# A change to a kernel

A Trainium2 kernel in raw Bass. Each change is traced through the code before it is run; then its result is given, and at the end why.

## The inputs

From the reference program:

~~~python
kernel_name = 'mk_seq_postln_d1_jaxref_r8_72d564'
_drawn_inputs = setup_inputs
def setup_inputs(seed: int=0):
    np.random.seed(seed)
    _w = jnp.asarray
    def _L0_attn_setup():
        import jax, jax.numpy as jnp
        import numpy as np
        EMBED_DIM = 256
        NUM_HEADS = 16
        HEAD_DIM = EMBED_DIM // NUM_HEADS
        BASE = 10000.0
        def rotate_half(x):
            half = x.shape[-1] // 2
            x1, x2 = (x[..., :half], x[..., half:])
            return jnp.concatenate([-x2, x1], axis=-1)
        def apply_rope(x, base=BASE):
            S, Dh = (x.shape[-2], x.shape[-1])
            inv_freq = 1.0 / base ** (jnp.arange(0, Dh, 2, dtype=jnp.float32) / Dh)
            t = jnp.arange(S, dtype=jnp.float32)
            freqs = jnp.einsum('i,j->ij', t, inv_freq)
            emb = jnp.concatenate([freqs, freqs], axis=-1)
            return x * jnp.cos(emb) + rotate_half(x) * jnp.sin(emb)
        key = jax.random.key(seed)
        ks = jax.random.split(key, 9)
        B, S, D = (2, 256, EMBED_DIM)
        xavier = lambda k, shape: jax.random.uniform(k, shape, jnp.float32, -1.0, 1.0) * float(np.sqrt(6.0 / (shape[0] + shape[1])))
        return {'x': jax.random.normal(ks[0], (B, S, D), jnp.float32), 'q_w': xavier(ks[1], (D, D)), 'k_w': xavier(ks[2], (D, D)), 'v_w': xavier(ks[3], (D, D)), 'q_b': jnp.zeros((D,), jnp.float32), 'k_b': jnp.zeros((D,), jnp.float32), 'v_b': jnp.zeros((D,), jnp.float32), 'out_w': xavier(ks[4], (D, D)), 'out_b': jnp.zeros((D,), jnp.float32)}
    _L0_attn_in = _L0_attn_setup()
    def _L0_ffn_setup():
        import jax, jax.numpy as jnp
        import numpy as np
        B, S, H, E, I, TOPK = (1, 128, 256, 16, 128, 2)
        SCALE = 1.0
        key = jax.random.key(seed)
        k0, k1, k2, k3 = jax.random.split(key, 4)
        hidden_states = jax.random.normal(k0, (B, S, H), dtype=jnp.float32)
        gate_w = jax.random.normal(k1, (E, H), dtype=jnp.float32) * 0.02
        gate_up_proj = jax.random.normal(k2, (E, H, 2 * I), dtype=jnp.float32) / np.sqrt(H)
        down_proj = jax.random.normal(k3, (E, I, H), dtype=jnp.float32) / np.sqrt(I)
        return {'hidden_states': hidden_states, 'gate_w': gate_w, 'gate_up_proj': gate_up_proj, 'down_proj': down_proj}
    _L0_ffn_in = _L0_ffn_setup()
    _d = {'L0_attn_x': _L0_attn_in['x'], 'L0_attn_q_w': _L0_attn_in['q_w'], 'L0_attn_k_w': _L0_attn_in['k_w'], 'L0_attn_v_w': _L0_attn_in['v_w'], 'L0_attn_q_b': _L0_attn_in['q_b'], 'L0_attn_k_b': _L0_attn_in['k_b'], 'L0_attn_v_b': _L0_attn_in['v_b'], 'L0_attn_out_w': _L0_attn_in['out_w'], 'L0_attn_out_b': _L0_attn_in['out_b'], 'L0_ffn_gate_w': _L0_ffn_in['gate_w'], 'L0_ffn_gate_up_proj': _L0_ffn_in['gate_up_proj'], 'L0_ffn_down_proj': _L0_ffn_in['down_proj']}
    _x0 = _d['L0_attn_x']
    _d['L0_attn_x'] = jax.random.normal(jax.random.fold_in(jax.random.key(seed), 1), (16, 256, 256), dtype=_x0.dtype)
    del _x0
    return _d
def setup_inputs(seed=0):
    import zlib
    import numpy as np
    out = dict(_drawn_inputs(seed))
    spreads = {'L0_attn_q_b': (0.0, 0.1),
     'L0_attn_k_b': (0.0, 0.1),
     'L0_attn_v_b': (0.0, 0.1),
     'L0_attn_out_b': (0.0, 0.1)}
    factors = {}
    for name, (base, spread) in spreads.items():
        noise = np.random.default_rng([zlib.crc32(name.encode()), seed]).standard_normal(out[name].shape)
        drawn = base * np.exp(spread * noise) if base else spread * noise
        out[name] = jnp.asarray(drawn.astype(out[name].dtype))
    for name, factor in factors.items():
        out[name] = (out[name] * factor).astype(out[name].dtype)
    return out
~~~

## The kernel

This version passes the check below. Parts that the changes do not touch are left out, as marked.

~~~python
from contextlib import ExitStack
import concourse.bass as bass
import numpy as np
from concourse import mybir
ALU = mybir.AluOpType
ACT = mybir.ActivationFunctionType
AX = mybir.AxisListType
F32 = mybir.dt.float32
BF16 = mybir.dt.bfloat16
F16 = mybir.dt.float16
I32 = mybir.dt.int32
U32 = mybir.dt.uint32
P = 128
B, S, D = 16, 256, 256
H, DH = 16, 16
E, I, TOPK = 16, 128, 2
TOK = B * S
TILES = TOK // P
KC = D // P
ST = S // P
EPS = 1e-5
# ... lines 22 to 24 left out
CAP = TOK + P
DEAD = NBLK - TOK * TOPK // P
SLOTS = E * CAP + DEAD * P
ROW = D + 2
GT = 4
GROUPS = TILES // GT
WARM_UP = 8
QROWS = 6 * DH
# ... lines 33 to 39 stand in the diff
NCONST = _at
UNITS = [
# ... lines 42 to 49 stand in the diff
]
NAMES = [u[1] for u in UNITS]
LAG = {u[1]: u[2] for u in UNITS}
BANK = {name: n % 2 for n, name in enumerate(NAMES)}
MAXLAG = 6
ITERATIONS = B + MAXLAG
ROUTE_STEPS = 6
def runs(i, lag):
    return 0 <= i - lag < B
def build(nc, x, xT, wqkT, wvT, woT, gateT, bqk, bv, bo, gup, down, const, pads, out):
# ... lines 60 to 62 left out
    xs_dram = nc.dram_tensor("xs_dram", (SLOTS, ROW), F32).ap()
    ys_dram = nc.dram_tensor("ys_dram", (TOK * TOPK + (E + DEAD) * P, D), F32).ap()
    ys_t = ys_dram[0:TOK * TOPK].rearrange("(t p k) d -> p t (k d)", p=P, k=TOPK)
    with ExitStack() as ctx:
        def sb(name, shape, dt=F32):
            return ctx.enter_context(nc.sbuf_tensor(name, shape, dt))
        def sem(name):
            return ctx.enter_context(nc.semaphore(name))
        cst = sb("cst", [P, NCONST])
# ... lines 72 to 78 stand in the diff
        wqk = sb("wqk", [P, KC, 2 * D])
# ... lines 80 to 97 stand in the diff
        max_twice = sb("max_twice", [P, ST, 2, 16])
        max_hi = sb("max_hi", [16, 2, S], BF16)
        mT = sb("mT", [16, 2, S], BF16)
        probs = sb("probs", [P, 4, 4, S])
        outT = sb("outT", [P, 2, 4, S])
# ... lines 103 to 107 left out
        moments = sb("moments", [P, ST, 2])
        vareps = sb("vareps", [P, ST])
        rstd = sb("rstd", [P, ST])
        shift = sb("shift", [P, ST])
        x1 = sb("x1", [P, TILES, ROW])
# ... lines 113 to 121 left out
        slot_i = sb("slot_i", [P, TILES, TOPK], I32)
# ... lines 123 to 125 left out
        wgu = sb("wgu", [P, KC, E, 2 * I])
        late = stacks[:].rearrange("p a b c h t -> p (a b c h t)").bitcast(F32)
        wgu_flat = wgu[:].rearrange("p c e f -> p c (e f)")
        wdn_flat = late[:, 0:E * D]
        wdn = wdn_flat.rearrange("p (e h) -> p e h", e=E)
        answers = [flat.rearrange("p (g a n) -> p g a n", g=GROUPS // 2, a=GT)
# ... lines 132 to 138 stand in the diff
        xgT = V_f[:, 0:2 * D].rearrange("p (u c t) -> p u c t", u=2, c=KC)
        sg = V_f[:, 2 * D:2 * D + 2 * I].rearrange("p (u i) -> p u i", u=2)
        inter = V_f[:, 2 * D + 2 * I:2 * D + 4 * I].rearrange("p (u i) -> p u i", u=2)
        interT = V_f[:, 2 * D + 4 * I:2 * D + 6 * I].rearrange("p (u t) -> p u t", u=2)
# ... lines 143 to 158 left out
        ps_score = ctx.enter_context(nc.psum_tensor("ps_score", [P, 2, 4, S], F32))
        ps_max = ctx.enter_context(nc.psum_tensor("ps_max", [P, 2, ST, S], F32))
        ps_unit = ctx.enter_context(nc.psum_tensor("ps_unit", [P, 2, 512], F32))
        s_const, s_wqk, s_w, s_experts = (sem("const_loaded"), sem("qk_weights_loaded"), sem("weights_loaded"),
                                          sem("experts_loaded"))
        s_setup, s_setup_pool = sem("setup_vector"), sem("setup_pool")
        s_xqk = [sem(f"xT_qk_loaded{u}") for u in range(2)]
        s_xv = [sem(f"xT_v_loaded{u}") for u in range(2)]
        s_xn = [sem(f"xn_loaded{u}") for u in range(2)]
        s_stack = [sem(f"stack_half_loaded{u}") for u in range(2)]
        s_mrows = [sem(f"max_rows_loaded{g}") for g in range(2)]
        filled = {n: sem(f"filled_{n}") for n in NAMES}
        emptied = {n: sem(f"emptied_{n}") for n in NAMES}
        s_score, s_exp = sem("score_pair_filled"), sem("exp_pair_done")
# ... lines 173 to 179 stand in the diff
        s_first = sem("first_expert_noted")
        s_route, s_chosen, s_running = sem("route_step"), sem("experts_chosen"), sem("running_sums")
        s_slot, s_scat = sem("slots_known"), sem("rows_placed")
        s_count, s_table, s_turned = sem("counts_filled"), sem("block_table_step"), sem("block_table_turned")
        s_of, s_answer = sem("experts_spread"), sem("answer_rows_known")
        s_pad, s_padded, s_be = sem("pad_rows_known"), sem("pad_rows_written"), sem("block_table_ready")
        s_weight = sem("top_weights_step")
        s_xg = [sem(f"rows_loaded{u}") for u in range(8)]
        s_xt, s_xte = sem("block_xT_filled"), sem("block_xT_emptied")
        s_gu, s_sg, s_in = sem("gate_up_filled"), sem("gate_silu_done"), sem("inter_done")
        s_it, s_ite = sem("interT_filled"), sem("interT_emptied")
        s_y, s_ye = sem("block_y_filled"), sem("block_y_emptied")
        s_ys = [sem(f"block_y_written{u}") for u in range(4)]
        s_yt = [sem(f"answers_loaded{g}") for g in range(GROUPS)]
        s_warm = sem("silu_table_loaded")
        s_zi, s_zn = sem("z_var_inverted"), sem("z_newton_step")
        s_z, s_zs, s_zm, s_zv, s_zr, s_o = (sem("z_step"), sem("z_stats"), sem("z_moments"), sem("z_var_eps"),
                                            sem("z_rstd"), sem("out_done"))
        s_out = [sem(f"out_written{u}") for u in range(2)]
        def unit(name, dt=F32):
            bank = ps_unit[:, BANK[name], :]
            return bank if dt == F32 else bank.bitcast(dt)
        def wait_bank(pe, i, name):
            n = NAMES.index(name)
            for back in range(1, len(UNITS) * (MAXLAG + 2)):
                m = n - back
                turn = i + (m // len(UNITS))
# ... lines 207 to 213 stand in the diff
        def was_emptied(engine, i, name):
# ... lines 215 to 252 stand in the diff
        def _(sp):
            sp.dma_start(xT_qk[:, 0], xT_c[:, :, 0:S]).then_inc(s_xqk[0], 16)
            sp.dma_start(wqk[:], wqkT.rearrange("(c p) n -> p c n", p=P)).then_inc(s_wqk, 16)
            sp.dma_start(bqk_sb[:], bqk).then_inc(s_wqk, 16)
            sp.dma_start(cst[:], const).then_inc(s_const, 16)
            for dst, src in ((wv[:], wvT.rearrange("(c p) n -> p c n", p=P)),
# ... lines 259 to 271 stand in the diff
                    if i >= 1:
                        sp.wait_ge(filled["qk1"], i)
                    sp.dma_start(xT_qk[:, 1 - u], xT_c[:, :, (i + 1) * S:(i + 2) * S]).then_inc(s_xqk[1 - u], 16)
                if runs(i, 1):
                    if i >= 3:
                        sp.wait_ge(filled["vv"], i - 2)
                    sp.dma_start(xT_v[:, 1 - u], xT_c[:, :, (i - 1) * S:i * S]).then_inc(s_xv[1 - u], 16)
                if runs(i, 3):
                    if i >= 5:
                        sp.wait_ge(s_xb, i - 4)
                    sp.dma_start(xn[:, 1 - u], x_t[:, (i - 3) * ST:(i - 2) * ST, :]).then_inc(s_xn[1 - u], 16)
                if i == 2:
                    sp.dma_start(xs_dram[E * CAP:, :], pads[E * P:, :]).then_inc(s_padded, 16)
                for n, at in enumerate(WGU_AT):
                    if at == i:
                        chunk, e = n // 2, (n % 2) * (E // 2)
                        sp.dma_start(wgu[:, chunk, e:e + E // 2],
# ... lines 289 to 303 stand in the diff
            sp.wait_ge(s_pad, 1)
            for e in range(0, E, 2):
                at = sp.value_load(pad_i[0:1, e:e + 1], min_val=0, max_val=E * CAP)
                sp.dma_start(xs_dram[bass.ds(at, P), :], pads[e * P:(e + 1) * P, :]).then_inc(s_padded, 16)
            def load(b, u8, first):
                at = sp.value_load(tab_i[0:1, 1, bass.ds(b, 1)], min_val=0, max_val=SLOTS - P)
# ... lines 310 to 312 left out
                sp.dma_start(xg[:, u8, :], xs_dram[bass.ds(at, P), :]).then_inc(s_xg[u8], 16)
            sp.wait_ge(s_be, 1)
            sp.wait_ge(s_padded, 16 * (E + 1))
            sp.wait_ge(s_scat, 16 * TOPK * TILES)
# ... lines 317 to 336 left out
        def _(pool):
            pool.memset(half_neg[:], -0.5).then_inc(s_setup_pool, 1)
            pool.memset(V[:], 0.0).then_inc(s_setup_pool, 1)
            pool.wait_ge(s_setup_pool, 2)
# ... lines 341 to 347 stand in the diff
                for t in range(ST):
                    n = ST * b + t
# ... lines 350 to 392 stand in the diff
                apart(pool)
                pool.indirect_dma_start(out=ys_dram,
                                        out_offset=bass.IndirectOffsetOnAxis(ap=answer_i[:, u4:u4 + 1], axis=0),
                                        in_=yb[:, u4, :], in_offset=None).then_inc(s_ys[u4], 16)
# ... lines 397 to 400 left out
        def _(act):
            def empty(i, name, dst, src):
                is_filled(act, i, name)
                nc.scalar.copy(dst, src).then_inc(emptied[name], 1)
            def exp(b, pair):
                slot = pair % 4
                act.wait_ge(s_score, 8 * b + pair + 1)
                if pair >= 4:
                    act.wait_ge(filled[f"pv{(pair - 4) // 2}"], b + 1)
# ... lines 410 to 415 stand in the diff
                    nc.scalar.activation(x1[:, ST * b + t, 0:D], y[:, t, :], ACT.Identity, scale=rstd[:, t:t + 1],
                                         bias=shift[:, t:t + 1]).then_inc(s_x1, 1)
            def maxima_twice(b, g):
                act.wait_ge(s_red, 16 * b + 8 * g + 8)
                nc.scalar.copy(max_twice[:, :, g].rearrange("p t (l h) -> p t l h", l=2),
                               negmax[:, :, g].unsqueeze(2).to_broadcast([P, ST, 2, 8])).then_inc(s_twice, 1)
            def first_expert(b):
                act.wait_ge(s_route, ROUTE_STEPS * b + 5)
                nc.scalar.copy(x1[:, ST * b:ST * b + ST, D + 1], best_i[:, :, 0]).then_inc(s_first, 1)
            for i in range(ITERATIONS):
                u = i % 2
                for step in range(8):
# ... lines 428 to 434 left out
                    for s, name, ulag in UNITS:
                        if s != step or not runs(i, ulag):
                            continue
                        if name[:2] == "pv":
                            g = int(name[2])
                            if i >= 5:
                                act.wait_ge(filled["tr1"], i - 4)
                            empty(i, name, outT[:, 1 - u, g, :], unit(name)[:, 0:S])
                        elif name[:2] == "mt":
                            g = int(name[2])
                            is_filled(act, i, name)
                            nc.scalar.copy(max_hi[:, g, :], unit(name)[0:16, 0:S]).then_inc(s_mhi, 1)
                            was_emptied(act, i, name)
                            act.dma_start(stacks[QROWS:SROWS, (u + ulag) % 2, 0, g],
                                          mT[:, g, :]).then_inc(s_mrows[g], 16)
                        elif name == "vv":
# ... lines 451 to 462 stand in the diff
                            empty(i, name, x1T[:], unit(name).rearrange("p (c t) -> p c t", c=KC))
                        elif name == "lg":
                            b = i - ulag
                            is_filled(act, i, name)
                            if b >= 1:
# ... lines 468 to 474 stand in the diff
            nc.scalar.activation(sg[:, 0, 0:1], half_neg[:, 0:1], ACT.Silu).then_inc(s_warm, 1)
            act.wait_ge(s_warm, 1)
            act.wait_ge(s_pad, 1)
            for e in range(1, E, 2):
                at = act.value_load(pad_i[0:1, e:e + 1], min_val=0, max_val=E * CAP)
                act.dma_start(xs_dram[bass.ds(at, P), :], pads[e * P:(e + 1) * P, :]).then_inc(s_padded, 16)
            def xT_out(b, u):
# ... lines 482 to 484 left out
                nc.scalar.copy(xgT[:, u].rearrange("p c t -> p (c t)"), ps_score[:, 0, 2 * u, :]).then_inc(s_xte, 1)
# ... lines 486 to 507 left out
        def _(dve):
            V_ = nc.vector
            V_.memset(ones16[:], 1.0).then_inc(s_setup, 1)
            pair = float(np.array([0x3F803F80], np.uint32).view(np.float32)[0])
# ... lines 512 to 518 stand in the diff
            dve.wait_ge(s_setup_pool, 4)
            def reduce_head(b, h):
                dve.wait_ge(s_max, 16 * b + h + 1)
                if b >= 1 and h % 8 == 0:
                    dve.wait_ge(s_twice, 2 * (b - 1) + h // 8 + 1)
                V_.tensor_reduce(negmax[:, :, h // 8, h % 8], ps_max[:, h % 2], X, ALU.max, negate=True).then_inc(s_red, 1)
            def unit_out(i, u, name):
# ... lines 526 to 535 stand in the diff
                    if b >= 1:
                        dve.wait_ge(s_mrows[g], 16 * b)
                    V_.scalar_tensor_tensor(out=mT[:, g, :], in0=max_hi[:, g, :], scalar=c("lower")[0:16, :],
                                            in1=unit(name)[0:16, 0:S], op0=ALU.mult, op1=ALU.add).then_inc(emptied[name], 1)
                elif name[:2] == "tr":
                    t = int(name[2])
                    sums = unit(name).rearrange("p (h j) -> p h j", j=32)
                    V_.reciprocal(inv[:, t, :], sums[:, :, DH:DH + 1].rearrange("p h j -> p (h j)")).then_inc(s_inv, 1)
                    dve.wait_ge(s_inv, ST * b + t + 1)
                    V_.tensor_tensor(attn[:, t].rearrange("p (h d) -> p h d", h=H), sums[:, :, 0:DH],
                                     inv[:, t, :].unsqueeze(2).to_broadcast([P, H, DH]), ALU.mult).then_inc(emptied[name], 1)
                elif name == "op":
                    dve.wait_ge(s_xb, b + 1)
                    if b >= 1:
                        dve.wait_ge(s_x1, ST * b)
                    V_.tensor_tensor(y[:], unit(name).rearrange("p (t d) -> p t d", t=ST), xb[:],
                                     ALU.add).then_inc(emptied[name], 1)
# ... lines 553 to 564 left out
            def route(b, n):
                at = ROUTE_STEPS * b
# ... lines 567 to 581 left out
                    V_.tensor_tensor(picked[:], c("expert").unsqueeze(1).unsqueeze(1).to_broadcast([P, ST, TOPK, E]),
                                     best_i[:, :, 0:TOPK].unsqueeze(3).to_broadcast([P, ST, TOPK, E]),
                                     ALU.is_equal).then_inc(s_route, 1)
                elif n == 7:
                    dve.wait_ge(s_route, at + 6)
                    if b >= 2:
                        dve.wait_ge(filled["ps"], b - 1)
                        dve.wait_ge(s_running, ST * (b - 1) + 1)
                    V_.tensor_tensor(chosen16[:, b % 2], picked[:, :, 0], picked[:, :, 1], ALU.add).then_inc(s_chosen, 1)
            for i in range(ITERATIONS):
                u = i % 2
                if i == 1:
                    dve.wait_ge(s_bias, 1)
                    V_.tensor_tensor(bo_sb[:], ps_max[:, 0, 0, :], bo_sb[:], ALU.add).then_inc(s_bo, 1)
                for step in range(8):
                    units = [name for s, name, lag in UNITS if s == step and runs(i, lag)]
                    for n in range(max(2, len(units))):
                        if n < 2 and runs(i, 2):
                            reduce_head(i - 2, 2 * step + n)
                        if n < 2 and runs(i, 5):
# ... lines 602 to 609 stand in the diff
                ins.then_inc(s_table, 1)
                dve.wait_ge(s_table, table_steps[0])
            dve.wait_ge(s_count, 1)
            V_.tensor_copy(pad_i[:], ps_max[0:1, 0, 0, 0:E]).then_inc(s_pad, 1)
            done(V_.tensor_tensor(blocks_i[:, 0], ps_max[:, 0, 0, 0:E], c("base"), ALU.subtract))
# ... lines 615 to 627 left out
            done(V_.tensor_scalar(turn16[:], c("ident"), tab_f[:, 4:5], None, ALU.mult))
# ... lines 629 to 704 left out
            def final(g):
                u = g % 2
                dve.wait_ge(s_zr, g + 1)
                root, var, half = z_rs[:, u], z_var[:, u], z_inv[:, u]
# ... lines 709 to 725 left out
        def _(pe):
            T = nc.tensor
            ident = c("ident")
            def scores(b, pair, par):
# ... lines 730 to 733 left out
                for n in range(2):
                    head = 2 * pair + n
                    for kt in range(ST):
                        mm = T.matmul(ps_score[:, pair % 2, 2 * n + kt, :],
                                      stacks[0:SROWS, par, 1, head // 8, head % 8, kt * P:(kt + 1) * P],
                                      stacks[0:SROWS, par, 0, head // 8, head % 8, :], start=True, stop=True)
                mm.then_inc(s_score, 1)
            def max_scores(b, head, par):
                if head % 8 == 0:
                    pe.wait_ge(s_stack[head // 8], 16 * STACK_DMAS * (b + 1))
                if 16 * b + head >= 2:
                    pe.wait_ge(s_red, 16 * b + head - 1)
                for qt in range(ST):
                    mm = T.matmul(ps_max[:, head % 2, qt, :],
                                  stacks[0:QROWS, par, 0, head // 8, head % 8, qt * P:(qt + 1) * P],
                                  stacks[0:QROWS, par, 1, head // 8, head % 8, :], start=True, stop=True)
                mm.then_inc(s_max, 1)
            def fill(i, name):
                b = i - LAG[name]
# ... lines 753 to 777 stand in the diff
                    for qt in range(ST):
                        mm = T.transpose(unit(name)[0:16, qt * P:(qt + 1) * P],
                                         max_twice[:, qt, g], ident)
                elif name[:2] == "pv":
                    g = int(name[2])
                    pe.wait_ge(s_exp, 8 * b + 2 * g + 2)
                    was_emptied(pe, b + LAG["vv"], "vv")
                    for kt in range(ST):
                        for n in range(4):
                            pair = 2 * g + n // 2
                            mm = T.matmul(unit(name)[32 * n:32 * n + 32, 0:S], V[:, par, kt, 4 * g + n, :],
                                          probs[:, pair % 4, 2 * (n % 2) + kt, :], start=(kt == 0), stop=(kt == ST - 1))
                elif name[:2] == "tr":
                    t = int(name[2])
                    was_emptied(pe, b + LAG["pv3"], "pv3")
                    for g in range(4):
                        mm = T.transpose(unit(name)[:, g * P:(g + 1) * P], outT[:, par, g, t * P:(t + 1) * P], ident)
                elif name in ("at", "xt"):
# ... lines 796 to 799 left out
                    for k in range(KC):
                        for t in range(ST):
                            rows = attn[:, t] if name == "at" else x1[:, ST * b + t, 0:D]
                            mm = T.transpose(unit(name)[:, k * S + t * P:k * S + (t + 1) * P],
                                             rows[:, k * P:(k + 1) * P], ident)
                elif name in ("op", "lg"):
                    before, lhs, wt, n = ("at", attnT, wo, D) if name == "op" else ("xt", x1T, gw, E)
                    was_emptied(pe, b + LAG[before], before)
                    for t in range(ST):
                        for k in range(KC):
                            mm = T.matmul(unit(name)[:, t * n:(t + 1) * n], lhs[:, k, t * P:(t + 1) * P], wt[:, k, :],
                                          start=(k == 0), stop=(k == KC - 1))
                elif name == "ps":
                    pe.wait_ge(s_chosen, b + 1)
                    pe.wait_ge(s_running, ST * b + ST)
                    place = unit(name)[:, 0:ST * E]
                    T.matmul(place, before16[:], chosen16[:, par].rearrange("p t e -> p (t e)"), start=True, stop=False)
                    mm = T.matmul(place, ones16[:], running16[:, ST * b:ST * b + ST].rearrange("p t e -> p (t e)"),
                                  start=False, stop=True)
                mm.then_inc(filled[name], 1)
            pe.wait_ge(s_wqk, 32)
            for i in range(ITERATIONS):
# ... lines 822 to 828 stand in the diff
                    mm.then_inc(s_bias, 1)
                if i == 2:
                    pe.wait_ge(s_bo, 1)
                for step in range(8):
                    units = [name for s, name, lag in UNITS if s == step and runs(i, lag)]
                    lag, pair = (3, step + 2) if step < 6 else (2, step - 6)
                    if runs(i, lag):
# ... lines 836 to 842 left out
            T.matmul(ps_max[:, 0, 0, 0:E], ones16[:], running16[:, TILES], start=True, stop=True).then_inc(s_count, 1)
            pe.wait_ge(s_table, 13)
            for n in range(2):
                mm = T.transpose(ps_score[0:1, 1, n, 0:P], tab_f[:, n:n + 1], ident)
# ... lines 847 to 856 left out
            def expert(b):
                return pe.value_load(tab_i[0:1, 0, bass.ds(b, 1)], min_val=0, max_val=(E - 1) * D)
            def blk(k, place):
# ... lines 860 to 863 left out
                if full or k < NBLK:
# ... lines 865 to 868 left out
                    for n in range(KC):
                        mm = T.transpose(ps_score[:, 0, 2 * u, n * P:(n + 1) * P], xg[:, u8, n * P:(n + 1) * P], ident)
                    mm.then_inc(s_xt, 1)
                if full or 0 <= k - 1 < NBLK:
# ... lines 873 to 876 left out
                    for n in range(KC):
                        mm = T.matmul(ps_score[:, 1, 2 * u, :], xgT[:, u, n, :],
# ... lines 879 to 904 left out
def constants():
    a = np.zeros((P, NCONST), np.float32)
    def put(name, v):
        lo, hi = CONST[name]
        a[:, lo:hi] = np.asarray(v, np.float32).reshape(-1, hi - lo)
    p = np.arange(P)
    put("ident", np.eye(P))
    put("before", p[:, None] < p[None, :])
    inv_freq = (np.float32(1.0) / np.float32(10000.0) ** (np.arange(0, DH, 2, dtype=np.float32) / np.float32(DH)))
    angle = (np.arange(S, dtype=np.float32)[:, None] * inv_freq.astype(np.float32)).astype(np.float32)
    cos, sin = np.cos(angle), np.sin(angle)
# ... lines 916 to 923 stand in the diff
    put("first", e * (CAP // P))
    put("base", e * CAP - (P - 1))
    put("answer", TOPK * (P * np.arange(TILES)[None, :] + p[:, None]))
    put("lower", np.where((p >= 8) & (p < 16), -1, 0))
    put("place", np.stack([p, P * p], 1))
# ... lines 929 to 934 left out
def kernel(L0_attn_x, L0_attn_q_w, L0_attn_k_w, L0_attn_v_w, L0_attn_q_b, L0_attn_k_b, L0_attn_v_b,
# ... lines 936 to 938 left out
    def arr(v):
        return np.ascontiguousarray(v)
    def by_dim(w):
        w = np.asarray(w)
        return w.reshape(2, 8, DH, -1).transpose(0, 2, 1, 3).reshape(w.shape)
    x = np.asarray(L0_attn_x).reshape(TOK, D)
    bqk = np.concatenate([by_dim(L0_attn_q_b), by_dim(L0_attn_k_b)])
    arrays = {
        "x": arr(x),
        "xT": arr(x.T),
        "wqkT": arr(np.concatenate([by_dim(L0_attn_q_w), by_dim(L0_attn_k_w)]).T),
# ... lines 950 to 956 stand in the diff
        "down": arr(L0_ffn_down_proj),
        "const": constants(),
        "pads": pad_rows(),
# ... lines 960 to 967 left out
~~~

## The check

Each version is built for the chip and then run in the instruction-level simulator with its race detector on. The run must end, and the outputs must be finite and agree with the reference within bounds. A version can fail by a data race, a semaphore race, a deadlock, NaN or inf, wrong values, a read of memory that it has not written, or a refusal by the build. The simulator fills memory that was never written with NaN and refuses most reads of bytes that still belong to an earlier tile.

## Change 1, to the kernel above

~~~diff
--- before.py
+++ after.py
@@ -33,7 +33,7 @@
 SROWS = QROWS + 2
 CONST = {}
 _at = 0
-for _name, _n in (("ident", P), ("before", P), ("cos", ST * P), ("sin", ST * P), ("expert", E),
+for _name, _n in (("ident", P), ("before", P), ("cos", S), ("sin", S), ("expert", E),
                   ("upto", E * E), ("first", E), ("base", E), ("place", 2), ("lower", 1), ("answer", TILES)):
     CONST[_name] = (_at, _at + _n)
     _at += _n
@@ -42,8 +42,8 @@
     (0, "qk0", 0), (0, "lg", 5), (0, "mt1", 3),
     (1, "tr0", 4), (1, "tr1", 4), (1, "pv0", 3),
     (2, "at", 4), (2, "pv1", 3), (2, "ps", 6),
-    (3, "tp0", 1), (3, "op", 4),
-    (4, "tp1", 1), (4, "qk1", 0), (4, "tp2", 1), (4, "mt0", 2),
+    (3, "op", 4),
+    (4, "qk1", 0), (4, "mt0", 2),
     (5, "pv2", 3),
     (6, "vv", 2),
     (7, "pv3", 3), (7, "xt", 4),
@@ -72,7 +72,6 @@
         def c(name):
             a, b = CONST[name]
             return cst[:, a:b]
-        ident16 = sb("ident16", [P, P], BF16)
         before16 = sb("before16", [P, P], F16)
         ones16 = sb("ones16", [P, P], F16)
         half_neg = sb("half_neg", [P, GT])
@@ -80,18 +79,16 @@
         wv = sb("wv", [P, KC, D])
         wo = sb("wo", [P, KC, D])
         gw = sb("gw", [P, KC, E])
-        bqk_sb = sb("bqk_sb", [P, 2 * D])
+        bqk_sb = sb("bqk_sb", [P, 4])
         bv_cols = sb("bv_cols", [P, KC, P])
         bo_sb = sb("bo_sb", [P, D])
         xT_qk = sb("xT_qk", [P, 2, KC, S])
         xT_v = sb("xT_v", [P, 2, KC, S])
         xn = sb("xn", [P, 2, ST, D])
         xb = sb("xb", [P, ST, D])
-        qk = sb("qk", [P, ST, 2 * D])
-        rope_a = sb("rope_a", [P, 2 * D])
-        rope_b = sb("rope_b", [P, 2 * D])
-        planes = sb("planes", [P, 2, ST, 3, 2 * D], BF16)
-        planesT = sb("planesT", [P, 4, 3, S], BF16)
+        rope_a = sb("rope_a", [P, 4, S])
+        rope_b = sb("rope_b", [P, 4, S])
+        planes = sb("planes", [P, 2, 4, 3, S], BF16)
         stacks = sb("stacks", [P, 2, 2, 2, 8, S], BF16)
         V = sb("V", [P, 2, ST, H, 32])
         negmax = sb("negmax", [P, ST, 2, 8])
@@ -132,7 +129,7 @@
                    for flat in (wgu[:].rearrange("p c e f -> p (c e f)"), late)]
         probs_f = probs[:].rearrange("p a b s -> p (a b s)")
         o = probs_f[:, 0:2 * GT * D].rearrange("p (u a h) -> p u a h", u=2, a=GT)
-        planes_f = planes[:].rearrange("p u t l n -> p (u t l n)").bitcast(F32)
+        planes_f = planes[:].rearrange("p u c l t -> p (u c l t)").bitcast(F32)
         z = planes_f[:, 0:2 * GT * D].rearrange("p (u a h) -> p u a h", u=2, a=GT)
         yb = planes_f[:, 2 * GT * D:2 * GT * D + 4 * D].rearrange("p (a h) -> p a h", a=4)
         V_f = V[:].rearrange("p u t h j -> p (u t h j)")
@@ -173,7 +170,10 @@
         s_max, s_red = sem("max_head_filled"), sem("max_head_reduced")
         s_twice, s_mhi = sem("max_twice_copied"), sem("max_high_part")
         s_bias, s_bo = sem("v_bias_projected"), sem("out_bias_ready")
-        s_rope = sem("rope_step")
+        s_cos = [sem(f"cos_product{j}") for j in range(2)]
+        s_swap = [sem(f"halves_swapped{j}") for j in range(2)]
+        s_rope = [sem(f"rope_step{j}") for j in range(2)]
+        s_high = [sem(f"rope_high_plane{j}") for j in range(2)]
         s_xb, s_inv = sem("x_with_bias"), sem("sums_inverted")
         s_stats, s_mom, s_ve, s_rstd, s_shift, s_x1 = (sem("ln_stats"), sem("ln_moments"), sem("ln_var_eps"),
                                                       sem("ln_rstd"), sem("ln_shift"), sem("x1_done"))
@@ -207,7 +207,12 @@
                 other = NAMES[m % len(UNITS)]
                 if BANK[other] == BANK[name] and runs(turn, LAG[other]):
                     if turn >= 0:
-                        pe.wait_ge(emptied[other], turn - LAG[other] + 1)
+                        b = turn - LAG[other]
+                        if other[:2] == "qk":
+                            pe.wait_ge(s_cos[int(other[2])], 2 * b + 2)
+                            pe.wait_ge(s_swap[int(other[2])], 4 * b + 4)
+                        else:
+                            pe.wait_ge(emptied[other], b + 1)
                     return
         def is_filled(engine, i, name):
             engine.wait_ge(filled[name], i - LAG[name] + 1)
@@ -215,38 +220,11 @@
             engine.wait_ge(emptied[name], i - LAG[name] + 1)
         def apart(engine):
             engine.nop(nofuse=True)
-        def rope(engine, ops, i, u, t):
-            n = 16 * i + 8 * t
-            cos = c("cos")[:, t * P:(t + 1) * P].unsqueeze(1).to_broadcast([P, 4, P])
-            sin = c("sin")[:, t * P:(t + 1) * P]
-            q4 = qk[:, t].rearrange("p (c n) -> p c n", c=4)
-            a4 = rope_a[:].rearrange("p (c n) -> p c n", c=4)
-            b4 = rope_b[:].rearrange("p (c n) -> p c n", c=4)
-            h = P // 2
-            if n > 0:
-                engine.wait_ge(s_rope, n)
-            engine.wait_ge(emptied[f"qk{t}"], i + 1)
-            ops.tensor_tensor(a4, q4, cos, ALU.mult).then_inc(s_rope, 1)
-            for lo, other in ((0, h), (h, 0)):
-                ops.tensor_tensor(b4[:, :, lo:lo + h], q4[:, :, other:other + h],
-                                  sin[:, lo:lo + h].unsqueeze(1).to_broadcast([P, 4, h]),
-                                  ALU.mult).then_inc(s_rope, 1)
-            engine.wait_ge(s_rope, n + 3)
-            ops.tensor_tensor(rope_a[:], rope_a[:], rope_b[:], ALU.add).then_inc(s_rope, 1)
-            if i >= 2:
-                engine.wait_ge(filled["tp2"], i - 1)
-            engine.wait_ge(s_rope, n + 4)
-            ops.tensor_scalar(planes[:, u, t, 0], rope_a[:], 1.0, 0.0, ALU.mult, ALU.add).then_inc(s_rope, 1)
-            engine.wait_ge(s_rope, n + 5)
-            ops.tensor_tensor(rope_b[:], rope_a[:], planes[:, u, t, 0], ALU.subtract).then_inc(s_rope, 1)
-            engine.wait_ge(s_rope, n + 6)
-            ops.tensor_scalar(planes[:, u, t, 1], rope_b[:], 1.0, 0.0, ALU.mult, ALU.add).then_inc(s_rope, 1)
-            engine.wait_ge(s_rope, n + 7)
-            ops.tensor_tensor(planes[:, u, t, 2], rope_b[:], planes[:, u, t, 1], ALU.subtract).then_inc(s_rope, 1)
         N_W_DMA = 5
         STACK_DMAS = 12
         WGU_AT = (0, 0, 4, 5)
         STACK_AT = (0, 3 * DH, 5 * DH)
+        ROPE = 5
         X = AX.X
         block = ctx.enter_context(nc.Block())
         @block.sync
@@ -259,13 +237,13 @@
                              (wo[:], woT.rearrange("(c p) n -> p c n", p=P)),
                              (gw[:], gateT.rearrange("(c p) n -> p c n", p=P)), (bv_cols[:], bv.rearrange("(c p) n -> p c n", p=P)), (bo_sb[:], bo)):
                 sp.dma_start(dst, src).then_inc(s_w, 16)
-            def stack_plane(b, u, hh, l):
-                for j in range(3 - l):
-                    at = STACK_AT[j] + l * DH
-                    sp.dma_start(stacks[at:at + DH, u, 0, hh], planesT[:, hh, l, :]).then_inc(s_stack[hh], 16)
+            def stack_plane(b, u, j, hh, l):
+                sp.wait_ge(s_high[j], b + 1)
+                if l:
+                    sp.wait_ge(s_rope[j], ROPE * b + 3 + l)
                 for n in range(3 - l):
-                    at = STACK_AT[l] + n * DH
-                    sp.dma_start(stacks[at:at + DH, u, 1, hh], planesT[:, 2 + hh, l, :]).then_inc(s_stack[hh], 16)
+                    at = STACK_AT[l] + n * DH if j else STACK_AT[n] + l * DH
+                    sp.dma_start(stacks[at:at + DH, u, j, hh], planes[:, u, 2 * j + hh, l, :]).then_inc(s_stack[hh], 16)
             for i in range(ITERATIONS):
                 u = i % 2
                 if runs(i + 1, 0):
@@ -289,15 +267,12 @@
                                      gup[e:e + E // 2, chunk * P:(chunk + 1) * P, :].rearrange("e p f -> p e f")
                                      ).then_inc(s_experts, 16)
                 if runs(i, 1):
-                    for l in range(3):
-                        was_emptied(sp, i, f"tp{l}")
-                        if l == 0 and runs(i, 3):
-                            sp.wait_ge(s_score, 8 * (i - 3) + 4)
-                        stack_plane(i - 1, 1 - u, 0, l)
-                    if runs(i, 3):
-                        sp.wait_ge(s_score, 8 * (i - 3) + 8)
-                    for l in range(3):
-                        stack_plane(i - 1, 1 - u, 1, l)
+                    for hh in range(2):
+                        if runs(i, 3):
+                            sp.wait_ge(s_score, 8 * (i - 3) + 4 * hh + 4)
+                        for j in range(2):
+                            for l in range(3):
+                                stack_plane(i - 1, 1 - u, j, hh, l)
                 if i == B + 2:
                     sp.wait_ge(s_score, 8 * B)
                     sp.dma_start(wdn, down.rearrange("e p h -> p e h")).then_inc(s_experts, 16)
@@ -341,7 +316,6 @@
             pool.memset(V[:, :, :, :, DH:DH + 1], 1.0).then_inc(s_setup_pool, 1)
             pool.wait_ge(s_const, 16)
             pool.tensor_copy(x1[:, :, D], c("answer")).then_inc(s_setup_pool, 1)
-            pool.wait_ge(s_w, 16 * N_W_DMA)
             pool.tensor_copy(running16[:, 0], c("first")).then_inc(s_running, 1)
             def running_sums(b):
                 pool.wait_ge(s_chosen, b + 1)
@@ -350,43 +324,70 @@
                     pool.wait_ge(s_running, n + 1)
                     pool.tensor_tensor(running16[:, n + 1], running16[:, n], chosen16[:, b % 2, t],
                                        ALU.add).then_inc(s_running, 1)
-            def place_rows(b):
+            def place_rows(b, t):
                 pool.wait_ge(s_slot, b + 1)
                 pool.wait_ge(s_first, b + 1)
-                for t in range(ST * b, ST * b + ST):
-                    for k in range(TOPK):
-                        pool.indirect_dma_start(out=xs_dram,
-                                                out_offset=bass.IndirectOffsetOnAxis(ap=slot_i[:, t, k:k + 1], axis=0),
-                                                in_=x1[:, t, :], in_offset=None).then_inc(s_scat, 16)
+                for k in range(TOPK):
+                    pool.indirect_dma_start(out=xs_dram,
+                                            out_offset=bass.IndirectOffsetOnAxis(ap=slot_i[:, ST * b + t, k:k + 1], axis=0),
+                                            in_=x1[:, ST * b + t, :], in_offset=None).then_inc(s_scat, 16)
+            def turn(b, j):
+                two = slice(2 * j, 2 * j + 2)
+                sin = c("sin").unsqueeze(1).to_broadcast([P, 2, S])
+                pool.wait_ge(s_swap[j], 4 * b + 4)
+                pool.tensor_tensor(rope_b[:, two], rope_b[:, two], sin, ALU.mult).then_inc(s_rope[j], 1)
+                pool.wait_ge(s_cos[j], 2 * b + 2)
+                pool.wait_ge(s_rope[j], ROPE * b + 1)
+                pool.tensor_tensor(rope_a[:, two], rope_a[:, two], rope_b[:, two], ALU.add).then_inc(s_rope[j], 1)
+            def split(b, u, j):
+                two = slice(2 * j, 2 * j + 2)
+                pool.wait_ge(s_high[j], b + 1)
+                pool.tensor_tensor(rope_b[:, two], rope_a[:, two], planes[:, u, two, 0], ALU.subtract).then_inc(s_rope[j], 1)
+                pool.wait_ge(s_rope[j], ROPE * b + 3)
+                pool.tensor_scalar(planes[:, u, two, 1], rope_b[:, two], 1.0, 0.0, ALU.mult, ALU.add).then_inc(s_rope[j], 1)
+                pool.wait_ge(s_rope[j], ROPE * b + 4)
+                pool.tensor_tensor(planes[:, u, two, 2], rope_b[:, two], planes[:, u, two, 1],
+                                   ALU.subtract).then_inc(s_rope[j], 1)
+            def residual(b, u):
+                pool.wait_ge(s_xn[u], 8 * (b - u) + 16)
+                if b >= 1:
+                    pool.wait_ge(emptied["op"], b)
+                else:
+                    pool.wait_ge(s_bo, 1)
+                pool.tensor_tensor(xb[:], xn[:, u], bo_sb[:].unsqueeze(1).to_broadcast([P, ST, D]),
+                                   ALU.add).then_inc(s_xb, 1)
+            def scale_and_shift(b):
+                pool.wait_ge(s_mom, ST * b + ST)
+                pool.tensor_scalar(vareps[:], moments[:, :, 1], 1.0, EPS, ALU.mult, ALU.add).then_inc(s_ve, 1)
+                if b >= 1:
+                    pool.wait_ge(s_x1, ST * b)
+                pool.tensor_scalar(shift[:], moments[:, :, 0], -1.0, 0.0, ALU.mult, ALU.add).then_inc(s_ve, 1)
+                pool.wait_ge(s_ve, 2 * b + 2)
+                pool.tensor_tensor(rstd[:], vareps[:], half_neg[:, 0:ST], ALU.pow).then_inc(s_rstd, 1)
+                pool.wait_ge(s_rstd, b + 1)
+                pool.tensor_tensor(shift[:], shift[:], rstd[:], ALU.mult).then_inc(s_shift, 1)
             for i in range(ITERATIONS):
                 u = i % 2
                 if runs(i, 6):
                     running_sums(i - 6)
                 if runs(i, 4):
-                    b = i - 4
-                    pool.wait_ge(s_xn[u], 8 * (b - u) + 16)
-                    if b >= 1:
-                        pool.wait_ge(emptied["op"], b)
-                    else:
-                        pool.wait_ge(s_bo, 1)
-                    pool.tensor_tensor(xb[:], xn[:, u], bo_sb[:].unsqueeze(1).to_broadcast([P, ST, D]),
-                                       ALU.add).then_inc(s_xb, 1)
-                if runs(i, 0) and i > 0:
-                    rope(pool, pool, i, u, 0)
+                    residual(i - 4, u)
+                if runs(i, 0):
+                    if i == 0:
+                        pool.wait_ge(s_const, 16)
+                    turn(i, 0)
+                if runs(i, 6):
+                    place_rows(i - 6, 0)
+                if runs(i, 0):
+                    split(i, u, 0)
+                if runs(i, 6):
+                    place_rows(i - 6, 1)
+                if runs(i, 0):
+                    turn(i, 1)
                 if runs(i, 4):
-                    pool.wait_ge(s_mom, ST * b + ST)
-                    pool.tensor_scalar(vareps[:], moments[:, :, 1], 1.0, EPS, ALU.mult, ALU.add).then_inc(s_ve, 1)
-                    if b >= 1:
-                        pool.wait_ge(s_x1, ST * b)
-                    pool.tensor_scalar(shift[:], moments[:, :, 0], -1.0, 0.0, ALU.mult, ALU.add).then_inc(s_ve, 1)
-                    pool.wait_ge(s_ve, 2 * b + 2)
-                    pool.tensor_tensor(rstd[:], vareps[:], half_neg[:, 0:ST], ALU.pow).then_inc(s_rstd, 1)
-                    pool.wait_ge(s_rstd, b + 1)
-                    pool.tensor_tensor(shift[:], shift[:], rstd[:], ALU.mult).then_inc(s_shift, 1)
-                if runs(i, 0) and i > 0:
-                    rope(pool, pool, i, u, 1)
-                if runs(i, 6):
-                    place_rows(i - 6)
+                    scale_and_shift(i - 4)
+                if runs(i, 0):
+                    split(i, u, 1)
             def place_answers(b, u4):
                 pool.wait_ge(s_answer, b + 1)
                 pool.wait_ge(s_ye, b + 1)
@@ -410,6 +411,13 @@
                 elif b >= 1:
                     act.wait_ge(filled[f"pv{(pair + 4) // 2}"], b)
                 nc.scalar.activation(probs[:, slot], ps_score[:, pair % 2], ACT.Exp, scale=SCALE).then_inc(s_exp, 1)
+            def high_plane(b, u, j):
+                act.wait_ge(s_rope[j], ROPE * b + 2)
+                if b >= 2:
+                    for half in s_stack:
+                        act.wait_ge(half, 16 * STACK_DMAS * (b - 1))
+                two = slice(2 * j, 2 * j + 2)
+                nc.scalar.copy(planes[:, u, two, 0], rope_a[:, two]).then_inc(s_high[j], 1)
             def normalise(b):
                 act.wait_ge(s_shift, b + 1)
                 for t in range(ST):
@@ -451,12 +459,18 @@
                             if i - ulag >= 2:
                                 act.wait_ge(filled["pv3"], i - ulag - 1)
                             empty(i, name, V[:, u, :, :, 0:DH], unit(name).rearrange("p (t h d) -> p t h d", t=ST, h=H))
-                        elif name[:2] == "tp":
-                            l = int(name[2])
-                            if i >= 2:
-                                for half in s_stack:
-                                    act.wait_ge(half, 16 * STACK_DMAS * (i - 1))
-                            empty(i, name, planesT[:, :, l, :], unit(name, BF16).rearrange("p (c t) -> p c t", c=4))
+                        elif name[:2] == "qk":
+                            j = int(name[2])
+                            is_filled(act, i, name)
+                            if i >= 1:
+                                act.wait_ge(s_rope[j], ROPE * i)
+                            h = P // 2
+                            for part in range(2):
+                                n = 2 * j + part
+                                for lo, other in ((0, h), (h, 0)):
+                                    nc.scalar.activation(rope_b[lo:lo + h, n, :],
+                                                         unit(name)[other:other + h, part * S:part * S + S], ACT.Identity,
+                                                         bias=bqk_sb[other:other + h, n:n + 1]).then_inc(s_swap[j], 1)
                         elif name == "at":
                             empty(i, name, attnT[:], unit(name).rearrange("p (c t) -> p c t", c=KC))
                         elif name == "xt":
@@ -468,7 +482,11 @@
                                 act.wait_ge(s_route, ROUTE_STEPS * (b - 1) + 1)
                             nc.scalar.activation(sig[:], unit(name)[:, 0:ST * E].rearrange("p (t e) -> p t e", t=ST),
                                                  ACT.Exp, scale=-1.0).then_inc(emptied[name], 1)
-                    if step == 5 and runs(i, 4):
+                    if step == 2 and runs(i, 0):
+                        high_plane(i, u, 0)
+                    if step == 5 and runs(i, 0):
+                        high_plane(i, u, 1)
+                    if step == 6 and runs(i, 4):
                         normalise(i - 4)
                     if step == 4 and runs(i, 5):
                         first_expert(i - 5)
@@ -512,7 +530,6 @@
             k_rows = stacks[QROWS:P, :, 1].rearrange("p a c h t -> p a (c h t)").bitcast(F32)
             V_.memset(k_rows, pair).then_inc(s_setup, 1)
             dve.wait_ge(s_const, 16)
-            V_.tensor_copy(ident16[:], c("ident")).then_inc(s_setup, 1)
             V_.tensor_copy(before16[:], c("before")).then_inc(s_setup, 1)
             dve.wait_ge(s_wqk, 32)
             dve.wait_ge(s_w, 16 * N_W_DMA)
@@ -526,10 +543,14 @@
                 b = i - LAG[name]
                 is_filled(dve, i, name)
                 if name[:2] == "qk":
-                    t = int(name[2])
+                    j = int(name[2])
                     if i >= 1:
-                        dve.wait_ge(s_rope, 16 * (b - 1) + 8 * t + 3)
-                    V_.tensor_tensor(qk[:, t], unit(name), bqk_sb[:], ALU.add).then_inc(emptied[name], 1)
+                        dve.wait_ge(s_rope[j], ROPE * (i - 1) + 3)
+                    for part in range(2):
+                        n = 2 * j + part
+                        V_.scalar_tensor_tensor(out=rope_a[:, n, :], in0=unit(name)[:, part * S:part * S + S],
+                                                scalar=bqk_sb[:, n:n + 1], in1=c("cos"), op0=ALU.add,
+                                                op1=ALU.mult).then_inc(s_cos[j], 1)
                 elif name[:2] == "mt":
                     g = int(name[2])
                     dve.wait_ge(s_mhi, 2 * b + g + 1)
@@ -602,8 +623,6 @@
                             route(i - 5, 2 * step + n)
                         if n < len(units) and units[n][:2] in ("qk", "mt", "tr", "op", "ps"):
                             unit_out(i, u, units[n])
-                            if i == 0:
-                                rope(dve, V_, 0, 0, int(units[n][2]))
             table_steps = [0]
             def done(ins):
                 table_steps[0] += 1
@@ -753,25 +772,18 @@
                 par = b % 2
                 wait_bank(pe, i, name)
                 if name[:2] == "qk":
-                    t = int(name[2])
+                    j = int(name[2])
                     pe.wait_ge(s_xqk[par], 8 * (b - par) + 16)
-                    for k in range(KC):
-                        mm = T.matmul(unit(name), xT_qk[:, par, k, t * P:(t + 1) * P], wqk[:, k, :],
-                                      start=(k == 0), stop=(k == KC - 1))
+                    for n in range(2 * j, 2 * j + 2):
+                        for k in range(KC):
+                            mm = T.matmul(unit(name)[:, (n % 2) * S:(n % 2) * S + S], wqk[:, k, n * P:(n + 1) * P],
+                                          xT_qk[:, par, k, :], start=(k == 0), stop=(k == KC - 1))
                 elif name == "vv":
                     pe.wait_ge(s_xv[par], 8 * (b - par) + 16)
                     for t in range(ST):
                         for k in range(KC):
                             mm = T.matmul(unit(name)[:, t * D:(t + 1) * D], xT_v[:, par, k, t * P:(t + 1) * P],
                                           wv[:, k, :], start=(k == 0), stop=(k == KC - 1))
-                elif name[:2] == "tp":
-                    l = int(name[2])
-                    out4 = unit(name, BF16).rearrange("p (c t) -> p c t", c=4)
-                    pe.wait_ge(s_rope, 16 * b + 16)
-                    for t in range(ST):
-                        for q in range(4):
-                            mm = T.transpose(out4[:, q, t * P:(t + 1) * P], planes[:, par, t, l, q * P:(q + 1) * P],
-                                             ident16[:])
                 elif name[:2] == "mt":
                     g = int(name[2])
                     pe.wait_ge(s_twice, 2 * b + g + 1)
@@ -822,7 +834,7 @@
                 if i == 1:
                     pe.wait_ge(s_w, 16 * N_W_DMA)
                     pe.wait_ge(s_const, 16)
-                    pe.wait_ge(s_setup, 4)
+                    pe.wait_ge(s_setup, 3)
                     pe.wait_ge(s_setup_pool, 4)
                     for k in range(KC):
                         mm = T.matmul(ps_max[:, 0, 0, :], bv_cols[:, k, :], wo[:, k, :], start=(k == 0), stop=(k == KC - 1))
@@ -916,8 +928,7 @@
     cos = np.concatenate([cos, cos], 1)
     sin = np.concatenate([-sin, sin], 1)
     for name, v in (("cos", cos), ("sin", sin)):
-        v = np.repeat(v.reshape(ST, P, DH, 1), 8, axis=3).transpose(1, 0, 2, 3)
-        put(name, v.reshape(P, ST * P))
+        put(name, np.repeat(v.T, 8, axis=0))
     e = np.arange(E)
     put("expert", e)
     put("upto", e[None, :] <= e[:, None])
@@ -950,7 +961,7 @@
         "wvT": arr(np.asarray(L0_attn_v_w).T),
         "woT": arr(np.asarray(L0_attn_out_w).T),
         "gateT": arr(np.asarray(L0_ffn_gate_w).T),
-        "bqk": arr(np.broadcast_to(bqk, (P, 2 * D))),
+        "bqk": arr(bqk.reshape(4, P).T),
         "bv": arr(np.broadcast_to(np.asarray(L0_attn_v_b)[:, None], (D, P))),
         "bo": arr(np.broadcast_to(np.asarray(L0_attn_out_b), (P, D))),
         "gup": arr(L0_ffn_gate_up_proj),
~~~

### Trace

1. The diff in order.
   - Constants: `cos`/`sin` get width S, rows become `np.repeat(v.T, 8, axis=0)`.
   - UNITS loses `tp0..tp2`; 16 names remain, so BANK parities shift.
   - `ident16`, `qk` and `planesT` go. `bqk_sb` becomes [P,4], `rope_a/b` become [P,4,S], `planes` becomes [P,2,4,3,S].
   - `s_rope` becomes a pair; `s_cos`, `s_swap`, `s_high` are new.
   - `wait_bank` treats `qk` specially.
   - SP: `stack_plane` reads `planes`; the `was_emptied` of `tp` goes.
   - Pool: `turn`, `split`, `residual`, `scale_and_shift`, and `place_rows` per tile; the `s_w` wait goes.
   - ACT: `high_plane`, the swap copies, `normalise` at step 6; the `tp` copy goes, with its `s_stack` wait.
   - DVE: the `qk` unit becomes a fused cos product; one setup copy goes.
   - PE: `qk` swaps its operands; `s_setup` is awaited at 3.
   - Host: `bqk.reshape(4, P).T`.

2. Layout. `by_dim` orders rows as (half, dh, head of 8), so partition p = 8*dh + h inside each 128. `v.T` is [16,256]; repeated by 8 it gives row 8*dh+h the values of dh. Rotating halves then exchanges partitions 0–63 and 64–127, and `(0, h), (h, 0)` with h=64 does that. The sign sits in `-sin` on the lower half. Column n of `bqk_sb` holds entries 128n..128n+127, matching `wqk[:, k, n * P:(n + 1) * P]`. Values agree.

3. Stack rows. For the old q, copies went to `STACK_AT[j] + l * DH`; the new j=0 form is `STACK_AT[n] + l * DH`, the same set. For k both give `STACK_AT[l] + n * DH`. Per half: two operands times 3+2+1 = 12 DMAs, equal to `STACK_DMAS`.

4. The rope chain. Pool adds 2 in `turn` and 3 in `split`, total 5 = ROPE. Batch 0: values 1,2,3,4,5; batch 15 ends at 80. May DVE overwrite `rope_a` while ACT copies the high plane? DVE waits `ROPE * (i - 1) + 3`; the third step runs after Pool saw `s_high`, so the copy is over. May ACT overwrite `rope_b` early? It waits `ROPE * i`, after the last reader. Both close.

5. First reads. Does ACT see `bqk_sb`? It waits `filled`, and PE waited `s_wqk` at 32. Pool reads `sin` after `s_const`. The dropped Pool `s_w` wait covered nothing else in the new prologue; `residual(0)` waits `s_bo`. Setup loses one increment, and 4 becomes 3.

6. Order of engines in iteration i. Pool runs `turn(i,0)` before `place_rows`, so ACT's step-2 `high_plane` is not held by it. `place_rows` needs the `ps` of step 2; `turn(i,1)` needs step 4; `scale_and_shift` needs `op` of step 3; `split(i,u,1)` needs ACT's step 5. ACT's step 6 `normalise` follows. No cycle shows.

7. PSUM. ACT's Identity reads and DVE's product read the same `qk` bank, both released by `filled`, with nothing ordering one against the other. The Trainium skill's PSUM page says that reads of one bank and quadrant by two engines also collide on the chip. The reads do not alter data, so whether the check reports them is not settled by the code; it stays a possible fault. The next PE filler of the bank waits `s_cos` at 2b+2 and `s_swap` at 4b+4, which covers both readers.

8. `s_stack` counting. Each half gets 12 DMAs of 16 per batch, so 192 per batch. PE waits `16 * STACK_DMAS * (b + 1)` in `max_scores`; for batch 0 that is 192. Can increments of batch 1 arrive before batch 0 is complete? In the old code, ACT at i=2 waited `s_stack` at 192 before writing `planesT` for batch 1, and SP waited that copy, so batch 1's DMAs came after all of batch 0's. That gate left with the `tp` block.

9. The new gate, middle trip, i=8, batch 7. SP waits `s_score` at 8*5+4 = 44, pair 3 of batch 5. By `lag, pair = (3, step + 2)` PE reaches it in iteration 8, step 1. The DVE loop places heads 0 and 1 of batch 6 in step 0; PE's call stands in left-out lines, but if it matches, `max_scores(6, 0)` already waited `s_stack[0]` at 192*7. The second half: pair 7 falls in step 5, head 8 in step 4. The count is then exact. Last trip, i=16: `runs(16, 3)` still holds, so the same closes.

10. First trips. At i=1, SP issues batch 0's 24 DMAs. At i=2, `runs(2, 3)` is false, so no score wait. The remaining SP waits are `filled["qk1"]` at 2, `s_high[j]` at 2, and `s_rope[j]` at 5+3+l.
    - `filled["qk1"]` at 2 is PE's iteration 1, where only `qk` units and the bias product run; heads of batch 0 start at lag 2.
    - `high_plane(1, ...)` has `if b >= 2:`, so batch 1 skips its `s_stack` wait.
    - Pool's `turn`/`split` for batch 1 wait on swap, cos, high and rope only.
    - Batch 1 uses parity 1 of `planes` and of `stacks`, so no buffer conflict forces a wait either.

11. So with batch 0's copies in flight, batch 1's 12 copies per half may be issued, each raising the same `s_stack[hh]`. Does the single SP queue settle it? The Trainium skill's DMA page states that completion is not FIFO per issuing engine, and that two in-flight DMAs on one semaphore can let a threshold pass early. For example, eleven of batch 0 plus 16 single increments shared between its twelfth and batch 1 give 192. Then PE's wait at 192 can pass with some rows of `stacks` parity 0 unwritten. ACT's `high_plane(2)` waits for the same 192 and could rewrite parity 0 of `planes` under an unfinished copy.

12. Weighing. Arithmetic, layouts, rope counters and engine order close. Step 7 is a possible bank conflict between two reads. Step 11 is a structural fault: no wait separates batch 0's increments of `s_stack` from batch 1's, and the waits at 192 can be met by either. The forecast is a semaphore race at the first two batches.

Verdict before the run: it fails with a semaphore race (chance of passing: 17 in 100).

### Result

The version failed with a data race.

~~~text
PsumBankConflict: PSUM bank conflict (core 0): DVE READ(ps_unit) and the earlier Activation READ(ps_unit) both use PSUM bank 6, partitions 0-31, and nothing orders them: the earlier instruction is Activation instruction #4 and engine DVE is only synchronized with Activation instructions through #0.
Prior Instruction I-2271 : ACT Activation out=[dt.float32@rope_b_set+65792:[[1024, 64], [1, 256]]] in=[dt.float32@ps_unit_set+256:[[1024, 64], [1, 256]], dt.float32@bqk_sb_set+1:[[4, 64], [1, 1]], 1, 0] func=ActivationFunctionType.Identity  update:S[halves_swapped0]++1
Current Instruction I-3882 : DVE TensorScalarPtr wait:S[filled_qk0]>=1 out=[dt.float32@rope_a_set:[[1024, 128], [1, 256]]] in=[dt.float32@ps_unit_set:[[1024, 128], [1, 256]], dt.float32@bqk_sb_set:[[4, 128], [1, 1]], dt.float32@cst_set+256:[[1107, 128], [1, 256]]] op0=AluOpType.add reverse0=False op1=AluOpType.mult reverse1=False apply_transpose=False is_tensor_scalar_addr=False is_scalar_tensor_tensor=True is_tensor_tensor_scan=False negate_second_output=False  update:S[cos_product0]++1
~~~

## Trying a fix

Step 7 found this: the message pairs ACT's Identity read (I-2271) with DVE's product (I-3882), which waits only `filled_qk0`; both read PSUM bank 6. The repair makes DVE wait `s_swap[j]`. Step 11's ungated batch 1 `s_stack` increments are mended too.

~~~diff
--- before.py
+++ after.py
@@ -271,4 +271,6 @@
                         if runs(i, 3):
                             sp.wait_ge(s_score, 8 * (i - 3) + 4 * hh + 4)
+                        elif i == 2:
+                            sp.wait_ge(s_stack[hh], 16 * STACK_DMAS)
                         for j in range(2):
                             for l in range(3):
@@ -547,4 +549,5 @@
                     if i >= 1:
                         dve.wait_ge(s_rope[j], ROPE * (i - 1) + 3)
+                    dve.wait_ge(s_swap[j], 4 * b + 4)
                     for part in range(2):
                         n = 2 * j + part
~~~

ACT adds four to `s_swap[j]` per batch, so `4 * b + 4` puts both DVE reads after all its reads, for qk0 and qk1 alike. At i=2, SP waits for 192 on each half before batch 1 raises it; later batches are gated through `s_score`. The new risk is a deadlock, if ACT's left-out lines before the swap wait for DVE work at or after the product; the printed order, `qk` first in steps 0 and 4, makes that unlikely. Chance of passing: 83 in 100.

The patched version passed the check.

The pass confirms that `s_swap[j]` orders the two readers; the patched version was not run on a chip. It cures the conflict and gives up overlap: DVE's products now wait for ACT's swaps and, through them from batch 1 on, for all five `s_rope` steps of the previous batch. In `wait_bank`, `s_cos` now implies `s_swap`. The `s_stack` hunk was not tested alone, and "later batches are gated" guesses at PE's left-out order.

## Why change 1 failed

The rule, on the Trainium skill's PSUM page, goes by bank and quadrant, reads against reads included; disjoint columns do not help. Before the change DVE alone read a filled `qk` unit, so no order between readers was needed. A run on the chip would be harmed when the reads overlap: that page measured `PSUM_COLLISION` and wrong data for ScalarE-read with VectorE-read.

The trace in hindsight. Step 7 found the right pair, then set it aside: "The reads do not alter data, so whether the check reports them is not settled by the code". The skill page it cites says that colliding reads mostly get wrong data, so the pair was a fault whatever the check did. The printed `mt` unit shows the needed order: DVE waits `s_mhi`, raised by ACT's copy, before it reads the same bank. Step 12 therefore ranked as merely possible a pair that batch 0 meets first, in iteration 0.

Step 11's semaphore race was never reported, since the check stopped earlier and the patch mended it before the second run. Its argument holds on the printed lines: nothing shown orders batch 1's increments of `s_stack` after batch 0's. In the patched version SP waits at i=2 for all 192 of batch 0 on each half before it issues batch 1's copies for that half. The counts of 12 DMAs, 192 and ROPE = 5 recount correctly.

To carry over. When a change gives one bank and quadrant of PSUM a second reading engine, check that the two readers are ordered against each other: a shared wait on the matmul does not, and reads at different columns of one bank and quadrant still collide.
